# A change to a kernel

A Trainium2 kernel in raw Bass. Each change is traced through the code before it is run; then its result is given, and at the end why.

## The inputs

From the reference program:

~~~python
kernel_name = 'mk_seq_postln_d2_jaxref_r8_17a64d'
~~~

The reference program's inputs, by name, type and shape:

~~~text
L0_attn_x: float32 [8, 512, 128]
L0_attn_Wk: float32 [128, 128]
L0_attn_Wq: float32 [128, 128]
L0_attn_Wv: float32 [128, 128]
L0_attn_Wo: float32 [128, 128]
L0_attn_bo: float32 [128]
L0_attn_kln_g: float32 [8]
L0_attn_kln_b: float32 [8]
L0_attn_qln_g: float32 [8]
L0_attn_qln_b: float32 [8]
L0_ffn_gamma_x: float32 [128]
L0_ffn_gamma_slot: float32 [128]
L0_ffn_slot_embeds: float32 [8, 64, 128]
L0_ffn_w1: float32 [128, 512]
L0_ffn_w2: float32 [512, 128]
L1_attn_Wq: float32 [128, 128]
L1_attn_Wk: float32 [128, 128]
L1_attn_Wv: float32 [128, 128]
L1_attn_Wb: float32 [128, 16]
L1_attn_Wo: float32 [128, 128]
L1_attn_ln1: float32 [128]
L1_attn_ln2: float32 [128]
L1_attn_Wg: float32 [128, 512]
L1_attn_Wu: float32 [128, 512]
L1_attn_Wd: float32 [512, 128]
L1_ffn_w1_w: float32 [512, 128]
L1_ffn_w1_s: float32 [512]
L1_ffn_w2_w: float32 [512, 128]
L1_ffn_w2_s: float32 [512]
L1_ffn_h1_w: float32 [512, 512]
L1_ffn_h1_s: float32 [512]
L1_ffn_h2_w: float32 [512, 512]
L1_ffn_h2_s: float32 [512]
L1_ffn_w3_w: float32 [128, 512]
L1_ffn_w3_s: float32 [128]
~~~

## The kernel

This version passes the check below. Parts that the changes do not touch are left out, as marked.

~~~python
from contextlib import ExitStack
import numpy as np
import concourse.bass as bass
from concourse import mybir
F32 = mybir.dt.float32
F32R = mybir.dt.float32r
BF16 = mybir.dt.bfloat16
I32 = mybir.dt.int32
ALU = mybir.AluOpType
ACT = mybir.ActivationFunctionType
X = mybir.AxisListType.X
P = 128
B, S, D = 8, 512, 128
NT = S // P
NH, HD = 16, 8
NG = NH // 4
NE, NS = 8, 64
N = NE * NS
# ... lines 19 to 26 left out
QUARTER = NC // 4
X_LATE = 19
# ... lines 29 to 33 left out
LN_EPS = 1e-5
# ... lines 35 to 37 left out
RSQRT_SCALE = 64.0 / 9
CREDIT = 1
class Handoff:
# ... lines 41 to 52 left out
    def filled(self, use, i):
        return i * len(self.order) + self.order.index(use) + 1
    def emptied(self, use, i):
        return i * self.total[self.engine[use]] + self.ordinal[use]
# ... lines 57 to 65 left out
class Ring:
# ... lines 67 to 72 left out
    def wait_free(self, pe, use, now, before):
        k = [u for _, u in self.seq].index(use)
        for part, index in ((self.seq[:k], now), (self.seq, before)):
            for h, u in reversed(part):
                if h in index and self.place[u] == self.place[use]:
                    pe.wait_ge(h.taken[h.engine[u]], CREDIT + h.emptied(u, index[h]))
                    return
class Order:
    def __init__(self, eng, done, per, i, first):
        self.eng, self.sem, self.base, self.n, self.first, self.per = eng, done, i * per, 0, first, per
        self.between = None
    def mark(self, ins):
        ins.then_inc(self.sem, 1)
        self.n += 1
    def settle(self):
        self.eng.wait_ge(self.sem, self.first + self.base + self.n)
    def complete(self):
        if self.between:
            self.between()
        self.settle()
    def step(self, ins):
        self.mark(ins)
        self.complete()
    def end(self, name):
        assert self.n == self.per, (name, self.n, self.per)
def build(nc, A, out, taps=None):
    ctx = ExitStack()
    with ctx:
        def sb(name, shape, dt=F32):
            return ctx.enter_context(nc.sbuf_tensor(name, shape, dt))
        def sem(name):
            return ctx.enter_context(nc.semaphore(name))
        ps = ctx.enter_context(nc.psum_tensor("ps", [P, 8, 512], F32))
        q_rep = nc.dram_tensor("q_rep", (NH, 4, HD, S), F32, kind="Internal").ap()
        k_rep = nc.dram_tensor("k_rep", (NH, 4, HD, S), F32, kind="Internal").ap()
        proj_d = nc.dram_tensor("proj_d", (B, 3, N2, P, TS), F32, kind="Internal").ap()
# ... lines 109 to 115 stand in the diff
        mask_qk = sb("mask_qk", [P, P], BF16)
        w_qkv = sb("w_qkv", [P, 3 * D])
        w_out = sb("w_out", [P, D])
        bias_o = sb("bias_o", [P, D])
        qk_gb = sb("qk_gb", [P, 4])
        slot_T = sb("slot_T", [P, N])
        gamma_x = sb("gamma_x", [P, 1])
        gamma_s = sb("gamma_s", [P, 1])
# ... lines 124 to 126 left out
        w_mix = sb("w_mix", [P, QW])
        w_o1 = sb("w_o1", [P, D])
        ln12 = sb("ln12", [P, 2])
        late = sb("late", [P, 14 * HID])
# ... lines 131 to 136 stand in the diff
        kr = sb("kr", [P, NG, S], F32R)
        hilo = sb("hilo", [P, 2, 2, S], F32R)
        class Carve:
            def __init__(self, at=0, of=arena):
                self.at, self.of = at, of
            def take(self, *shape):
                n = int(np.prod(shape))
                ap = self.of[:, self.at:self.at + n]
                self.at += n
                assert self.at <= self.of.shape[1], self.at
                if len(shape) == 2:
                    return ap.rearrange("p (a b) -> p a b", a=shape[0])
                if len(shape) == 3:
                    return ap.rearrange("p (a b c) -> p a b c", a=shape[0], b=shape[1])
                if len(shape) == 4:
                    return ap.rearrange("p (a b c d) -> p a b c d", a=shape[0], b=shape[1], c=shape[2])
                assert len(shape) == 1
                return ap
# ... lines 155 to 194 left out
        xT = c1.take(S)
        act_T = c1.take(S)
        qk = c1.take(NT, 2 * D)
        qk_var = c1.take(P)
        qk_r = c1.take(P)
        qk_t = c1.take(P)
        v_new = c1.take(NT, D)
# ... lines 202 to 204 left out
        prob_at = c1.at
# ... lines 206 to 226 left out
        qk_sq = c1.take(NT, 2 * D)
        qk_n = qk_sq
        heads_sq = qk_sq.rearrange("p t (w d) -> p (t w) d", d=HD)
        qk_T = c1.take(2, S)
        y_sq = c1.take(NT, D)
        y_moe = c1.take(NT, D)
        x1T = c1.take(S)
        x2T = c1.take(S)
        st_e = c1.take(8, NT)
        done_e = c1.take(4, D)
        proj = c1.take(3, S)
        beta_s = c1.take(S)[0:NH, :]
# ... lines 239 to 245 stand in the diff
        slot_n = c0.take(4)
# ... lines 247 to 252 stand in the diff
        x2t = [c2.take(4, D) for _ in range(2)]
        bn2 = c2.take(4, 6)
        bn4 = c2.take(4, 6)
        o_c = c2.take(HD, TS)
        assert c2.at <= prob_at
# ... lines 258 to 285 left out
        w_s = [c2.take(QUARTER * HD, CH, HD + 1) for _ in range(2)]
        k_u = [c2.take(QUARTER * HD, HD, CH + 1) for _ in range(2)]
        live = [tile[:, :, :, CH].rearrange("p (c v) d -> p c v d", v=HD) for tile in k_u]
        v_neg = [tile[:, :, :, HD].rearrange("p (c v) j -> p c v j", v=HD) for tile in w_s]
        st_both = slot_T[:, 256:256 + 64].rearrange("p (k a b) -> p k a b", k=2, a=8)
# ... lines 291 to 298 stand in the diff
        w_taken = sem("w_taken")
        w_final = sem("w_final")
# ... lines 301 to 303 left out
        x_loaded, xT_loaded = sem("x_loaded"), sem("xT_loaded")
        x_biased = sem("x_biased")
        f_ready, f_act, f_dve = sem("f_ready"), sem("f_act"), sem("f_dve")
# ... lines 307 to 311 left out
        qk_squared, qk_normed = sem("qk_squared"), sem("qk_normed")
        split_done, split_stored = sem("split_done"), [sem("q_split_stored"), sem("k_split_stored")]
        rep_loaded = [sem("rep_loaded_low"), sem("rep_loaded_high")]
        max_placed = [sem("max_placed_low"), sem("max_placed_high")]
        k_ready, k_dve = sem("k_ready"), sem("k_dve")
        s_ready, s_taken = sem("s_ready"), sem("s_taken")
        p_arrived, p_causal = sem("p_arrived"), sem("p_causal")
        p_ready, p_taken = sem("p_ready"), sem("p_taken")
# ... lines 320 to 325 left out
        v_placed, front_done = sem("v_placed"), sem("front_done")
# ... lines 327 to 347 left out
        setup_pool = sem("setup_pool")
        counted = [g_ready, g_act, tail_done, scan_done, w_placed, v_negated, f_ready, f_act, f_dve, pv_ready, pv_act, v_placed, front_done, x_loaded, xT_loaded, x_biased, t_ready, t_act, t_dve, n_ready, n_act, n_dve, moe_done, rec_done, qk_squared, qk_normed, split_done, *split_stored, *rep_loaded, *max_placed, k_ready, k_dve, s_ready, s_taken, p_ready, p_taken, p_causal, x1_ready, xr_ready, top_ready, inv_ready, x2_ready, proj_stored, x2_stored, m_ready, m_act, m_dve, pairs_made, l_squared, l_kb, norms_done, x2_added, h_done, a1_ready, a1_act, a1_dve, a2_ready, a2_act, a2_dve, gated1, gated2, qk_made, qkd_done, om_made, om_summed, ln3_done, ln4_done, hn_done, x3_ready, x4_ready, stored, dve_done, *sc_loaded, pre_loaded, pre_stored, wy_done, *x2_loaded, h_added, h_squared, o_stored, o_loaded, hist_kept, x1_done]
        F = Handoff(f_ready, {"act": f_act, "dve": f_dve}, [],
# ... lines 351 to 356 left out
        T = Handoff(t_ready, {"act": t_act, "dve": t_dve}, [],
# ... lines 358 to 391 left out
        NX = len(x_units)
        p_units = [(g, jt, pr) for g in range(NG) for jt in range(NT) for pr in range(2)]
# ... lines 394 to 445 left out
            return (p_mix_late, p_beta_late) if beside_last(b) else (p_mix, p_beta)
        def held(b):
# ... lines 448 to 453 stand in the diff
            return [(p.pairs[:, :, r * (r - 1) // 2:r * (r - 1) // 2 + r, :], kc[:, :, 0:r, :],
                     wc[:, :, r, 0:HD].unsqueeze(2).broadcast_to([P, NC, r, HD])) for r in range(1, CH)]
# ... lines 456 to 462 left out
        def _(sp):
            def load(dst, src, loaded=w_loaded, **kw):
                sp.dma_start(dst, src, **kw).then_inc(loaded, 16)
            def load_xT(b):
                sp.dma_start(xT, A["x_T"][b, :, :]).then_inc(xT_loaded, 16)
            def load_x(b, first=False):
                if not first:
                    sp.wait_ge(f_ready, CREDIT + F.filled(f"qkv{NT - 1}", b - 1))
                    load_xT(b)
                    sp.wait_ge(x_biased, CREDIT + b)
# ... lines 473 to 490 stand in the diff
            load(w_mix[:, 3 * D:], A["L1_attn_Wb"])
            load(ln12[:, 0:1], col("L1_attn_ln1"))
            load(ln12[:, 1:2], col("L1_attn_ln2"))
            load(e_w1, A["L0_ffn_w1"])
            load(e_w2, A["L0_ffn_w2"].rearrange("(c p) d -> p c d", p=P))
# ... lines 496 to 498 left out
            sp.wait_ge(setup_pool, 4)
# ... lines 500 to 502 left out
            def replicate(b):
                def store_part(j, c, part):
                    sp.dma_start((q_rep, k_rep)[j][:, c, :, :], hilo[:, j, part, :].bitcast(F32)).then_inc(split_stored[j], 16)
                sp.wait_ge(f_dve, CREDIT + F.emptied("qT", b))
                store_part(0, 0, 0)
                store_part(0, 1, 0)
# ... lines 509 to 523 stand in the diff
                        .then_inc(rep_loaded[half], 16)
            def place_maxima(b, h):
                sp.wait_ge((f_dve, k_dve)[h], CREDIT + (F.emptied("nm0", b), K.emptied("nm1", b))[h])
                for g in range(2 * h, 2 * h + 2):
                    rows = slice(4 * NT * (g % 2), 4 * NT * (g % 2) + 4 * NT)
                    sp.dma_start(qr[24:P:32, g, :].bitcast(F32), nm_T[h][rows, :]).then_inc(max_placed[h], 16)
# ... lines 530 to 542 left out
            def load_heads(b):
# ... lines 544 to 548 left out
                else:
                    sp.wait_ge(p_ready, CREDIT + B * len(p_units))
# ... lines 551 to 560 left out
            def turn(b, kept, tail, x):
# ... lines 562 to 569 left out
                    store_x2(tail)
                place_maxima(b + 1, 0)
                if x is not None:
# ... lines 573 to 581 stand in the diff
            turn(1, None, None, 3)
            turn(2, None, 0, 4)
            turn(3, None, 1, 5)
# ... lines 585 to 628 left out
            def step(t, mlp, done, h):
                if mlp is not None:
                    turn_o(mlp, mlp == 0)
                if 2 <= t + 1 < N2:
                    load_tile(t + 1, 1 - h)
                if done is not None:
                    store_x4(done)
                if mlp is not None and t + 1 < N2:
                    sp.wait_ge(a1_dve, CREDIT + A1.emptied("fo", mlp))
                    load_x2(t + 1, 1 - h)
            sp.wait_ge(pre_stored, CREDIT + (B - 3) * 16)
            sp.wait_ge(last_stored, 16)
            for t in range(2):
                sp.dma_start(sc[t][0:P - 2 * NH, :], scan_d[t, 0:B - 2, :, :].rearrange("b h w -> (b h) w")).then_inc(sc_loaded[t], 16)
            store_x2(B - 1)
            def keep(b, cols, loaded):
                for t in range(2):
                    sp.dma_start(sc[t][b * NH:(b + 1) * NH, cols], heads_of(b).out[t * NH:(t + 1) * NH, cols]).then_inc(loaded[t], 16)
# ... lines 647 to 673 left out
            sp.wait_ge(half_applied, 2)
            sp.dma_start(out_rows[0, :, bass.ds((N2 - 1) * TS, TS), :].rearrange("j t d -> t j d"), x4[0:TS, :, :]) \
                .then_inc(stored, 16)
            sp.wait_ge(stored, CREDIT + N2 * 32)
        @block.gpsimd
        def _(g):
            g.memset(ident[:, :], 0.0).then_inc(setup_pool, 1)
            g.memset(mask_qk[:, :], 0.0).then_inc(setup_pool, 1)
            g.memset(ones_zeros[:, 0, :], 0.0).then_inc(setup_pool, 1)
            g.memset(ones_zeros[:, 1, :], 1.0).then_inc(setup_pool, 1)
            g.wait_ge(setup_pool, 4)
            g.affine_select(out=ident[:, :], in_=ident[:, :], compare_op=ALU.not_equal, fill=1.0,
                            base=0, pattern=[[-1, P]], channel_multiplier=1).then_inc(setup_pool, 1)
            g.affine_select(out=mask_qk[:, :], in_=mask_qk[:, :], compare_op=ALU.is_ge, fill=MASK,
# ... lines 688 to 694 stand in the diff
                g.wait_ge(f_act, CREDIT + F.emptied(f"qkv{NT - 1}", b))
                g.wait_ge(qk_normed, CREDIT + b)
                g.tensor_tensor(qk_sq, qk, qk, ALU.mult).then_inc(qk_squared, 1)
            def low_part(b, j):
                g.wait_ge(f_dve, CREDIT + F.emptied(("qT", "kT")[j], b))
                g.tensor_tensor(hilo[:, j, 1, :], qk_T[:, j, :], hilo[:, j, 0, :].bitcast(F32), ALU.subtract) \
                    .then_inc(split_done, 1)
            def place_v(b):
                g.wait_ge(pv_ready, CREDIT + b * len(V.order))
                g.tensor_tensor(v_aug[:, :, :, 0:HD], v_new.rearrange("p t (h d) -> p t h d", d=HD),
                                v_aug[:, :, :, HD:HD + 1].broadcast_to([P, NT, NH, HD]), ALU.mult).then_inc(v_placed, 1)
# ... lines 706 to 711 left out
            def causal(b, gg, jt):
                g.wait_ge(p_taken, CREDIT + b * len(p_units) + gg * PU + 2 * jt + 2)
                g.sem_inc(p_arrived, 1)
# ... lines 715 to 717 left out
            def squares_heads(b, front):
                mix, _ = mix_of(b)
# ... lines 720 to 723 left out
                if front is not None:
                    g.wait_ge(f_ready, CREDIT + F.filled("kT", front))
# ... lines 726 to 749 left out
            def add_combined(b):
                g.wait_ge(t_act, CREDIT + T.emptied("mo", b))
                g.wait_ge(x1_ready, CREDIT + b + 1)
                g.tensor_tensor(y_moe, y_moe, x1, ALU.add).then_inc(moe_done, 1)
# ... lines 754 to 778 left out
            def last_slot():
                for gg in range(NG):
                    for jt in range(NT):
                        causal(B - 1, gg, jt)
                        if (gg, jt) == (0, 1):
                            squares_heads(B - 4, None)
# ... lines 785 to 793 stand in the diff
            slot(1, 0, 2, None)
            slot(2, 1, 3, None)
            with g.Fori(0, B - 4) as i:
                slot(i + 3, i + 2, i + 4, i)
            last_slot()
            def out_products(t, h, q, x3_first):
                cs = slice(q * QUARTER, (q + 1) * QUARTER)
                half, hs = q // 2, slice(q % 2 * QUARTER, (q % 2 + 1) * QUARTER)
# ... lines 802 to 823 left out
            def normalise_h(t, h):
                g.wait_ge(h_done, CREDIT + (t + 1) * DVE_H)
                g.tensor_tensor(hn, h1, st_h[:, 3, :].unsqueeze(2).broadcast_to([P, 4, D]), ALU.mult).then_inc(hn_done, 1)
                g.tensor_tensor(x2t[h], x2t[h], h1, ALU.add).then_inc(x2_added, 1)
            def step(scan, mlp, last, h, ahead=None, gated=0, x3_at=3):
                if last is not None:
                    for c in range(gated, HC):
                        gate_ab(last, c)
                if ahead is not None:
                    out_products(scan, h, 0, False)
                if mlp is not None:
                    normalise_h(mlp, 1 - h)
                    for c in range(HC):
                        gate_gu(mlp, c)
                if scan is not None:
                    if ahead is None:
                        out_products(scan, h, 0, False)
                    out_products(scan, h, 1, x3_at == 1)
                    out_products(scan, h, 2, ahead is not None)
                    if ahead is not None:
                        gate_ab(ahead, 0)
                        gate_ab(ahead, 1)
                    out_products(scan, h, 3, True)
# ... lines 847 to 857 left out
        def _(pe):
            def turn_weights(bank, srcs):
                for k, src in enumerate(srcs):
                    last = pe.transpose(ps[:, bank, k * P:(k + 1) * P], src, ident[:, :])
                return last
            def turn_mlp_weights():
                pe.wait_ge(raw_loaded, 4 * 16)
                for j, job in enumerate(s_jobs):
# ... lines 866 to 871 left out
                    turn_weights(j % 4, job).then_inc(w_ready, 1)
                pe.wait_ge(w_taken, len(s_jobs))
            def fill(use, turn):
                ring.wait_free(pe, use, *turn)
                return ps[:, ring.bank(use), :]
            def transposes(use, turn, srcs):
                bank = fill(use, turn)
                for k, src in enumerate(srcs):
                    last = pe.transpose(bank[0:src.shape[1], k * P:(k + 1) * P], src, ident[:, :])
                return last
            def project_qkv(b, turn, t):
                pe.wait_ge(xT_loaded, CREDIT + (b + 1) * 16)
                pe.matmul(fill(f"qkv{t}", turn)[:, 0:3 * D], xT[:, t * P:(t + 1) * P], w_qkv[:, :],
                          start=True, stop=True).then_inc(f_ready, 1)
            def transpose_qk(b, turn, j):
                if j == 0:
                    pe.wait_ge(qk_normed, CREDIT + b + 1)
                transposes(("qT", "kT")[j], turn, [qk_n[:, t, j * D:(j + 1) * D] for t in range(NT)]).then_inc(f_ready, 1)
# ... lines 890 to 896 stand in the diff
                if use in beside:
                    ring.wait_free(pe, use, *turn)
# ... lines 899 to 912 left out
            def idle_matmuls(n, bank=6):
                for _ in range(n):
                    pe.matmul(ps[:, bank, :], ident_b[:, :], mask_qk[:, :].unsqueeze(1).broadcast_to([P, 4, P]),
                              start=True, stop=True)
            def transpose_maxima(b, turn, h):
                pe.wait_ge(s_taken, CREDIT + b * NX + (h + 1) * (NX // 2))
                transposes(f"nm{h}", turn, [neg_max[:, 8 * h:8 * h + 8, :].rearrange("p h t -> p (h t)")]) \
                    .then_inc((f_ready, k_ready)[h], 1)
            def scores(b, gg, jt, turn):
                for k in range(gg * PU + 2 * jt, gg * PU + 2 * jt + 2):
                    if k == PU + 3:
                        idle_matmuls(2, ring.bank("nm1"))
                    _, _, pr = p_units[k]
# ... lines 926 to 931 left out
                    last.then_inc(p_ready, 1)
            def products(b, gg, jt):
# ... lines 934 to 937 left out
                pe.wait_ge(p_causal, CREDIT + b * NG * NT + gg * NT + jt + 1)
# ... lines 939 to 1021 left out
            def slot(b, moe, front, tail, before, last=False):
# ... lines 1023 to 1174 left out
                filled = moe is not None
                for end, piece in zip(UNITS_TO, pieces):
# ... lines 1177 to 1185 left out
                    elif filled and front is not None:
                        idle_matmuls(2)
                maxima_to(X_LATE)
                if front is not None and not filled:
# ... lines 1190 to 1214 stand in the diff
            now = slot(2, 1, 3, 0, now)
            with pe.Fori(0, B - 4) as i:
                slot(i + 3, i + 2, i + 4, i + 1, {N1: i + 2, K: i + 2, XE: i + 2, AS: i + 2, T: i + 1, F: i + 3, XL: i + 3, G: i})
            turn = slot(B - 1, B - 2, None, B - 3,
                        {N1: B - 2, K: B - 2, XE: B - 2, AS: B - 2, T: B - 3, F: B - 1, XL: B - 1, G: B - 4}, True)
# ... lines 1220 to 1227 left out
            def late_slot_logits(c):
                pe.matmul(late_bank(f"M{c}"), slot_T[:, c * P:(c + 1) * P], x1T, start=True, stop=True).then_inc(m_ready, 1)
            def late_token_logits(t):
                pe.matmul(late_bank(f"L{t}"), x1T[:, t * P:(t + 1) * P], slot_T[:, :], start=True, stop=True).then_inc(m_ready, 1)
# ... lines 1232 to 1254 left out
            pe.wait_ge(p_taken, CREDIT + B * len(p_units))
# ... lines 1256 to 1475 left out
        def _(act):
# ... lines 1477 to 1483 left out
            def take(R, use, b, dst, src, func=ACT.Copy, **kw):
                act.wait_ge(R.ready, CREDIT + R.filled(use, 0 if R is TL else b))
                bank = bank_of(R, use, b)
                return act.activation(dst, src(ps[:, bank, :]), func, **kw)
            def take_qkv(b, t):
                if t == 0:
                    act.wait_ge(qk_normed, CREDIT + b)
                    act.wait_ge(v_placed, CREDIT + b)
                take(F, f"qkv{t}", b, qk[:, t, :], lambda p: p[:, 0:2 * D])
                act.activation(v_new[:, t, :], ps[:, ring.bank(f"qkv{t}"), 2 * D:3 * D], ACT.Copy).then_inc(f_act, 1)
# ... lines 1494 to 1511 left out
            def take_logits(b, n, t):
                j, dst = {"L": (0, comb), "M": (1, disp_T)}[n]
                R, _ = moe_of(b)
# ... lines 1515 to 1517 left out
            def take_combine(b, t):
                R, _ = moe_of(b)
                take(R, f"cT{t}", b, comb_T[:, :, t * P:(t + 1) * P],
                     lambda p: p.rearrange("p (c s) -> p c s", c=4)).then_inc(R.taken["act"], 1)
            def take_gathered(b):
                R, _ = moe_of(b)
                act.wait_ge(inv_ready, CREDIT + b + 1)
                for c in range(4):
                    r = take(R, "sn", b, slots_n[:, c, :], lambda p: p[:, c * P:(c + 1) * P], ACT.Identity,
                             scale=z_inv[:, 1, c:c + 1])
                r.then_inc(R.taken["act"], 1)
            def take_slots(b):
                R, _ = moe_of(b)
                take(R, "slots", b, slots, lambda p: p, ACT.Identity, scale=gamma_x[:, 0:1]).then_inc(R.taken["act"], 1)
            def take_hidden(b, c):
                R, _ = moe_of(b)
                take(R, f"h{c}", b, (h_T if R is T else h_T_late)[:, c, :], lambda p: p, ACT.Gelu).then_inc(R.taken["act"], 1)
            def take_expert_out(b):
                R, _ = moe_of(b)
                take(R, "pr", b, done_e, lambda p: p.rearrange("p (c s) -> p c s", c=4)).then_inc(R.taken["act"], 1)
            def take_combined(b):
                act.wait_ge(inv_ready, CREDIT + b + 1)
                act.wait_ge(tail_done, CREDIT + b * DVE_TAIL)
                for t in range(NT):
                    r = take(T, "mo", b, y_moe[:, t, :], lambda p: p[:, t * D:(t + 1) * D], ACT.Identity,
                             scale=z_inv[:, 0, t:t + 1])
# ... lines 1544 to 1555 left out
            def slot(b, moe, front, tail, last=False):
# ... lines 1557 to 1616 left out
                    take_expert_out(moe)
                if b is not None:
                    act.activation(warm[:, :], ident[:, 0:1], ACT.Exp)
# ... lines 1620 to 1627 stand in the diff
            slot(2, 1, 3, 0)
            with act.Fori(0, B - 4) as i:
                slot(i + 3, i + 2, i + 4, i + 1)
# ... lines 1631 to 1639 left out
            def square_heads(b):
                act.wait_ge(norms_done, CREDIT + b * DVE_NORMS)
                mix, _ = mix_of(b)
                act.activation(heads_sq.rearrange("p (w t) d -> p w t d", w=2),
                               mix[:, 0:2 * HD, :].rearrange("p (w d) t -> p w t d", w=2), ACT.Square).then_inc(l_squared, 1)
# ... lines 1645 to 1838 left out
        def _(v):
            def rsqrt_steps(o, y, x, t):
                yield o.mark(v.tensor_scalar(y.bitcast(I32), x.bitcast(I32), -0.5, RSQRT_SEED, ALU.mult, ALU.add))
                yield o.mark(v.tensor_tensor(t, y, y, ALU.mult))
                yield o.mark(v.scalar_tensor_tensor(t, t, -0.5, x, ALU.mult, ALU.mult))
                yield o.mark(v.scalar_tensor_tensor(y, t, 1.5, y, ALU.add, ALU.mult))
                yield o.mark(v.tensor_tensor(t, y, y, ALU.mult))
                yield o.mark(v.tensor_tensor(t, t, x, ALU.mult))
                yield o.mark(v.scalar_tensor_tensor(t, t, -10.0 / 3, t, ALU.add, ALU.mult))
                yield o.mark(v.scalar_tensor_tensor(y, t, 5.0, y, ALU.add, ALU.mult))
            def rsqrt(o, y, x, t):
                for _ in rsqrt_steps(o, y, x, t):
                    o.complete()
# ... lines 1852 to 1869 left out
            def apply(o, dst, y, s, root):
                for t in range(NT):
                    r = v.tensor_scalar(dst[:, t, :], y[:, t, :], s[:, 0, t:t + 1], root[:, t:t + 1], ALU.subtract, ALU.mult)
                    if t < NT - 1:
                        o.mark(r)
                return r
# ... lines 1876 to 1905 stand in the diff
            def arrived(R, use, b):
                v.wait_ge(R.ready, CREDIT + R.filled(use, 0 if R is TL else b))
                return ps[:, bank_of(R, use, b), :]
# ... lines 1909 to 1915 stand in the diff
                v.tensor_tensor(qk_n.rearrange("p t (g d) -> p (t g) d", d=HD),
                                qk.rearrange("p t (g d) -> p (t g) d", d=HD),
                                qk_r.unsqueeze(2).broadcast_to([P, P, HD]), ALU.mult).then_inc(qk_normed, 1)
# ... lines 1919 to 1927 stand in the diff
                r.then_inc(f_dve, 1)
            def maximum(b, use):
                k = int(use[1:])
                it, pr, gs = x_units[k]
                v.wait_ge(s_ready, CREDIT + b * NX + k + 1)
# ... lines 1933 to 1935 left out
                v.tensor_reduce(heads[:, 2 * pr:2 * pr + 2, gs[0]:gs[-1] + 1],
                                ps[:, at:at + 2, 0:len(gs) * w].rearrange("p q (n w) -> p q n w", w=w),
                                X, ALU.max, negate=True).then_inc(s_taken, 1)
            def take_maxima(b, h):
                v.wait_ge(max_placed[h], CREDIT + b * 32)
                v.tensor_copy(nm_T[h].bitcast(F32R), arrived((F, K)[h], f"nm{h}", b)[0:2 * NH, 0:P]) \
                    .then_inc((f_dve, k_dve)[h], 1)
# ... lines 1943 to 1965 left out
            def top(b, n, t):
                R, _ = moe_of(b)
                v.tensor_reduce(neg_top[:, "LM".index(n), t:t + 1], arrived(R, f"{n}{t}", b), X, ALU.max, negate=True) \
                    .then_inc(top_ready, 1)
            def take_dispatch(b, c):
                R, _ = moe_of(b)
# ... lines 1972 to 2077 left out
            def advance(o, steps, n):
                for _ in range(n):
                    o.settle()
                    if next(steps, o) is o:
                        return
# ... lines 2083 to 2212 left out
            def border_tokens(fold):
# ... lines 2214 to 2260 left out
                advance(*fold_of(last), DVE_WY + 1)
                scale_queries(last)
                for _ in score_products(last):
# ... lines 2264 to 2277 stand in the diff
            slot(3, 2, 4, 1, 0, None)
            with v.Fori(0, B - 5) as i:
                slot(i + 4, i + 3, i + 5, i + 2, i + 1, i)
# ... lines 2281 to 2284 left out
            v.wait_ge(setup_dve, DVE_SETUP + 1)
            def arrived2(H, use, t):
                v.wait_ge(H.ready, CREDIT + H.filled(use, t))
                return ps[:, ring2.bank(use), :]
            def scan(t, h, o):
                v.wait_ge(sc_loaded[h], CREDIT + (t - h) * 16 + 48)
                kt = s_kd[h].rearrange("p d (c j) -> p c d j", j=CH)
                for c in range(NC):
                    half, at = c // QUARTER % 2, c % QUARTER
# ... lines 2294 to 2310 left out
            def sum_out(t, half, r):
                if half == 0:
                    v.wait_ge(o_stored, CREDIT + t * 16)
                v.wait_ge(om_made, CREDIT + t * 8 + 4 * half + r + 1)
# ... lines 2315 to 2317 left out
            def residual_h(t, h, meanwhile):
                v.wait_ge(x2_loaded[h], CREDIT + (t - h) * 16 + 32)
                v.tensor_tensor(h1, arrived2(A1, "wo", t).rearrange("p (b d) -> p b d", d=D), x2t[h], ALU.add).then_inc(h_added, 1)
# ... lines 2321 to 2325 left out
            def roots(t, which):
# ... lines 2327 to 2415 left out
            step(None, 7, 5, 0)
            step(None, None, 6, 1)
# ... lines 2418 to 2426 stand in the diff
DVE_WY = 9
DVE_SCAN = 4 * NC
# ... lines 2429 to 2433 left out
def kernel(**inputs):
    import concourse.bacc as bacc
    from concourse.bass_utils import run_bass_kernel_spmd
    nc = bacc.Bacc("TRN2", target_bir_lowering=False, num_devices=1)
# ... lines 2438 to 2443 stand in the diff
        args[name] = nc.dram_tensor(f"in_{name}", a.shape, mybir.dt.from_np(a.dtype), kind="ExternalInput").ap()
    shape, dtype = _OUTS[0]
    out = nc.dram_tensor("out_0", shape, mybir.dt.from_np(np.dtype(dtype)), kind="ExternalOutput").ap()
# ... lines 2447 to 2449 left out
~~~

## The check

Each version is built for the chip and then run in the instruction-level simulator with its race detector on. The run must end, and the outputs must be finite and agree with the reference within bounds. A version can fail by a data race, a semaphore race, a deadlock, NaN or inf, wrong values, a read of memory that it has not written, or a refusal by the build. The simulator fills memory that was never written with NaN and refuses most reads of bytes that still belong to an earlier tile.

## Change 1, to the kernel above

~~~diff
--- before.py
+++ after.py
@@ -109,7 +109,6 @@
         beta_d = nc.dram_tensor("beta_d", (B, N2, NH, TS), F32, kind="Internal").ap()
         scan_d = nc.dram_tensor("scan_d", (N2, B, NH, SCW), F32, kind="Internal").ap()
         o_d = nc.dram_tensor("o_d", (B, P, TS), F32, kind="Internal").ap()
-        gb_d = nc.dram_tensor("gb_d", (4, NH, HD), F32, kind="Internal").ap()
         x2_d = nc.dram_tensor("x2_d", (B, NT, P, D), F32, kind="Internal").ap()
         ident = sb("ident", [P, P])
         ident_b = sb("ident_b", [P, P], BF16)
@@ -131,6 +130,7 @@
         f_s = sb("f_s", [P, 4, HC])
         f_s3 = sb("f_s3", [P, 1])
         warm = sb("warm", [P, 1])
+        blank = sb("blank", [P, P], BF16)
         ARENA = 36736
         arena = sb("arena", [P, ARENA])
         qr = sb("qr", [P, NG, S], F32R)
@@ -239,7 +239,6 @@
         p_beta_late = c1.take(TS)
         nm_T = [c1.take(P)[0:2 * NH, :], x2T[0:2 * NH, 0:P]]
         c0 = Carve(moe_at)
-        raw_w = c0.take(4, P)
         raw_slot = c0.take(4, P)
         centre = c0.take(2 * NH)
         slot_sq = c0.take(4, P)
@@ -247,6 +246,13 @@
         slot_r = c0.take(4)
         slot_t = c0.take(4)
         ones_zeros = c0.take(2, S)
+        rows_of = c0.take(2 * HD)
+        copy_of = c0.take(4)
+        sign = c0.take(2)
+        low_gb = c0.take(4)
+        low_of = [qk_T[:, 0, :], qk_T[:, 1, :], act_T, x1T]
+        four_fold = Carve(prob_at).take(2 * NG, NT, P)
+        high_of = [hilo[:, k // 2, k % 2, :] for k in range(4)]
         c2 = Carve()
         sc = [c2.take(SCW) for _ in range(2)]
         s_wu, s_kd, s_qc, s_qkd = zip(*(parts(tile) for tile in sc))
@@ -291,8 +297,10 @@
         st_h, st4 = st_both[:, 0], st_both[:, 1]
         st3 = slot_T[:, 320:352].rearrange("p (a b) -> p a b", a=8)
         w_att, w_gb, w_first = sem("w_att"), sem("w_gb"), sem("w_first")
-        att_turned, slot_turned, att_taken, slot_taken = (
-            sem("att_turned"), sem("slot_turned"), sem("att_taken"), sem("slot_taken"))
+        slot_turned, att_taken, slot_taken = sem("slot_turned"), sem("att_taken"), sem("slot_taken")
+        blanked, gb_scaled = sem("blanked"), sem("gb_scaled")
+        tile_squared, tile_summed, qk_taken, scaled_four = sem("tile_squared"), sem("tile_summed"), sem("qk_taken"), sem("scaled_four")
+        parts_made, high_made, spread_ready, first_placed = sem("parts_made"), sem("high_made"), sem("spread_ready"), sem("first_placed")
         w_loaded = sem("w_loaded")
         consts = sem("consts")
         w_ready = sem("w_ready")
@@ -448,6 +456,8 @@
             return b - 1 if isinstance(b, int) and b >= B - 2 else b
         by_time = lambda mix, j: mix[:, j * HD:(j + 1) * HD, :].rearrange("p d t -> p t d")
         along = lambda r: r.unsqueeze(2).broadcast_to([P, TS, HD])
+        spread_order = [(0, 0, 4), (0, 1, 5), (1, 0, 7), (1, 1, 0), (0, 2, 4), (1, 2, 5), (0, 3, 7), (1, 3, 4)]
+        by_vector = (1,)
         def pair_rows(p):
             kc = p.kc.rearrange("p (c j) d -> p c j d", j=CH)
             wc = p.wu.rearrange("p (c j) w -> p c j w", j=CH)
@@ -473,18 +483,15 @@
                 sp.dma_start(xb, A["L0_attn_x"][bass.ds(b, 1), :, :].rearrange("o (t p) d -> p (o t) d", p=P)) \
                     .then_inc(x_loaded, 16)
             col = lambda n: A[n].rearrange("(d o) -> d o", o=1)
-            for j, n in enumerate(("Wq", "Wk", "Wv", "Wo")):
-                load(raw_w[:, j, :], A[f"L0_attn_{n}"], w_att)
+            load(w_qkv[:, :], A["qkv_T"], w_att)
             load_xT(0)
+            load(qk_gb[:, :], A["qk_rows"], w_gb)
             load_x(0, True)
-            for j, n in enumerate(("qln_g", "qln_b", "kln_g", "kln_b")):
-                load(gb_d[j, :, :], A[f"L0_attn_{n}"].partition_broadcast(NH), w_gb)
             load(raw_slot, A["L0_ffn_slot_embeds"].rearrange("e t d -> (e t) d").rearrange("(c p) d -> p c d", p=P), w_first)
             load(gamma_x[:, :], col("L0_ffn_gamma_x"), w_first)
             load(gamma_s[:, :], col("L0_ffn_gamma_slot"), w_first)
             load(bias_o[:, :], A["L0_attn_bo"].partition_broadcast(P), w_first)
-            sp.wait_ge(w_gb, 4 * 16)
-            load(qk_gb[:, :], gb_d.rearrange("j h d -> (h d) j"), w_first, allow_slow_non_contiguous=True)
+            load(w_out[:, :], A["out_T"])
             load(f_s3[:, :], col("L1_ffn_w3_s"))
             for j, n in enumerate(("Wq", "Wk", "Wv")):
                 load(w_mix[:, j * D:(j + 1) * D], A[f"L1_attn_{n}"])
@@ -509,15 +516,14 @@
                 sp.wait_ge(f_dve, CREDIT + F.emptied("kT", b))
                 store_part(1, 0, 0)
                 store_part(1, 2, 0)
-                sp.wait_ge(split_done, CREDIT + 2 * b + 1)
+                sp.wait_ge(split_done, CREDIT + 2 * b - 1)
                 store_part(0, 2, 1)
-                sp.wait_ge(split_done, CREDIT + 2 * b + 2)
+                sp.wait_ge(split_done, CREDIT + 2 * b)
                 store_part(1, 1, 1)
             def load_half(b, half):
-                if b > 0:
-                    sp.wait_ge(p_ready, CREDIT + (b - 1) * len(p_units) + (half + 1) * (len(p_units) // 2))
+                sp.wait_ge(p_ready, CREDIT + (b - 1) * len(p_units) + (half + 1) * (len(p_units) // 2))
                 for j, dst in enumerate((qr, kr)):
-                    sp.wait_ge(split_stored[j], CREDIT + (b + 1) * 48)
+                    sp.wait_ge(split_stored[j], CREDIT + b * 48)
                     gs = slice(2 * half, 2 * half + 2)
                     sp.dma_start(dst[:, gs, :].bitcast(F32),
                                  (q_rep, k_rep)[j].rearrange("(g h) c d t -> (h c d) g t", g=NG)[:, gs, :]) \
@@ -573,9 +579,6 @@
                     load_x(x)
                 if tail is not None:
                     load_heads(tail)
-            replicate(0)
-            load_half(0, 0)
-            load_half(0, 1)
             load_x(1)
             place_maxima(0, 0)
             turn(0, None, None, 2)
@@ -688,7 +691,7 @@
                             base=0, pattern=[[-1, P]], channel_multiplier=1).then_inc(setup_pool, 1)
             g.wait_ge(setup_pool, 6)
             g.tensor_copy(ident_b[:, :], ident[:, :]).then_inc(setup_pool, 1)
-            for x in counted:
+            for x in counted[2::3]:
                 g.sem_inc(x, CREDIT)
             g.memset(v_aug, 1.0).then_inc(setup_pool, 1)
             def squares(b):
@@ -785,9 +788,8 @@
                 squares_heads(B - 3, None)
             g.wait_ge(setup_pool, 8)
             g.wait_ge(w_first, W_FIRST * 16)
-            squares(0)
-            low_part(0, 0)
-            low_part(0, 1)
+            g.wait_ge(first_placed, 2 * NG)
+            g.wait_ge(f_act, CREDIT + F.emptied(f"qkv{NT - 1}", 0))
             place_v(0)
             add_bias(0, True)
             slot(0, None, 1, None)
@@ -890,7 +892,10 @@
             def scores_for_maxima(b, use, turn):
                 k = int(use[1:])
                 if k in (0, NX // 2):
-                    pe.wait_ge(rep_loaded[k * 2 // NX], CREDIT + (b + 1) * 32)
+                    if isinstance(b, int) and b == 0:
+                        pe.wait_ge(first_placed, NG * (1 + k * 2 // NX))
+                    else:
+                        pe.wait_ge(rep_loaded[k * 2 // NX], CREDIT + b * 32)
                 it, pr, gs = x_units[k]
                 pairs.wait_free(pe, use, *turn)
                 at = pairs.bank(use)
@@ -1190,25 +1195,44 @@
                     idle_matmuls(4)
                 return now
             first = ({F: 0, XL: 0}, {})
+            def blank_matmuls(n):
+                for _ in range(n):
+                    pe.matmul(ps[:, 6, :], blank[:, :], blank[:, :].unsqueeze(1).broadcast_to([P, 4, P]), start=True, stop=True)
+            pe.wait_ge(blanked, 1)
+            blank_matmuls(7)
             pe.wait_ge(setup_pool, 7)
-            pe.wait_ge(w_att, 4 * 16)
-            turn_weights(6, [raw_w[:, j, :] for j in range(4)]).then_inc(att_turned, 1)
             pe.wait_ge(att_taken, 1)
+            pe.wait_ge(xT_loaded, CREDIT + 16)
             for t in range(NT):
-                project_qkv(0, first, t)
-            pe.wait_ge(w_final, 1)
-            turn_weights(6, [raw_slot[:, j, :] for j in range(4)]).then_inc(slot_turned, 1)
-            transpose_qk(0, first, 0)
-            transpose_qk(0, first, 1)
-            pe.wait_ge(slot_taken, 1)
-            idle_matmuls(38)
-            pe.wait_ge(split_stored[1], CREDIT + 48)
-            idle_matmuls(12)
+                pe.matmul(ps[:, t, 0:3 * D], xT[:, t * P:(t + 1) * P], w_qkv[:, :], start=True, stop=True).then_inc(f_ready, 1)
+            blank_matmuls(10)
+            def spread_heads(i):
+                j, g, bank = spread_order[i]
+                if i < 7:
+                    pe.wait_ge(scaled_four, i + 1)
+                else:
+                    pe.wait_ge(qk_normed, CREDIT + 1)
+                if i == 3:
+                    pe.wait_ge(f_act, CREDIT + F.emptied(f"qkv{NT - 1}", 0))
+                if i >= 4:
+                    pe.wait_ge(first_placed, (1, 2, 3, 5)[i - 4])
+                for t in range(NT):
+                    r = pe.transpose(ps[:, bank, t * P:(t + 1) * P], four_fold[:, i, t, :], ident[:, :])
+                r.then_inc(spread_ready if i < 6 else f_ready, 1)
+            for i in range(4):
+                spread_heads(i)
+            blank_matmuls(8)
             for k in range(X_LATE):
                 idle_matmuls(2)
                 scores_for_maxima(0, f"x{k}", first)
+                if 1 <= k < 5:
+                    spread_heads(3 + k)
                 if k == NM_AT:
                     transpose_maxima(0, first, 0)
+                if k == X_LATE - 3:
+                    pe.wait_ge(w_final, 1)
+                    turn_weights(6, [raw_slot[:, j, :] for j in range(4)]).then_inc(slot_turned, 1)
+            pe.wait_ge(slot_taken, 1)
             now = slot(0, None, 1, None, first[0])
             pe.wait_ge(w_final, 2)
             now = slot(1, 0, 2, None, now)
@@ -1620,8 +1644,31 @@
                     take_x1(b)
                 if moe is not None:
                     take_combined(moe)
+            for x in counted[1::3]:
+                act.sem_inc(x, CREDIT)
+            act.wait_ge(setup_pool, 6)
+            act.activation(warm[:, :], ident[:, 0:1], ACT.Exp)
             for t in range(NT):
-                take_qkv(0, t)
+                act.wait_ge(f_ready, CREDIT + F.filled(f"qkv{t}", 0))
+                act.activation(qk_sq[:, t, :], ps[:, t, 0:2 * D], ACT.Square).then_inc(tile_squared, 1)
+            for t in range(NT):
+                r = act.activation(qk[:, t, :], ps[:, t, 0:2 * D], ACT.Copy)
+            r.then_inc(qk_taken, 1)
+            for t in range(NT):
+                act.activation(v_new[:, t, :], ps[:, t, 2 * D:3 * D], ACT.Copy).then_inc(f_act, 1)
+            act.wait_ge(gb_scaled, 1)
+            for i, (j, g, bank) in enumerate(spread_order):
+                if i in by_vector:
+                    continue
+                if i < 6:
+                    act.wait_ge(spread_ready, i + 1)
+                else:
+                    act.wait_ge(f_ready, CREDIT + F.filled(("qT", "kT")[j], 0))
+                if i >= 4:
+                    act.wait_ge(first_placed, i - 3)
+                for dst, gb in ((high_of[i % 4], qk_gb), (low_of[i % 4], low_gb)):
+                    act.activation(dst, ps[:, bank, :], ACT.Identity, scale=gb[:, 2 * j:2 * j + 1],
+                                   bias=gb[:, 2 * j + 1:2 * j + 2]).then_inc(parts_made, 1)
             act.wait_ge(setup_pool, 8)
             slot(0, None, 1, None)
             slot(1, 0, 2, None)
@@ -1876,30 +1923,72 @@
             def scaled(dst, y, s, n):
                 return v.tensor_tensor(dst, y, s.unsqueeze(2).broadcast_to([P, n, D]), ALU.mult)
             def centre_weights(o):
-                v.wait_ge(att_turned, 1)
-                o.step(v.tensor_reduce(centre, ps[:, 6, 0:2 * D].rearrange("p (g d) -> p g d", d=HD), X, ALU.add))
+                v.wait_ge(w_att, 16)
+                qk_w = w_qkv[:, 0:2 * D].rearrange("p (g d) -> p g d", d=HD)
+                o.step(v.tensor_reduce(centre, qk_w, X, ALU.add))
                 o.step(v.tensor_scalar(centre, centre, -1.0 / HD, None, ALU.mult))
-                o.step(v.tensor_tensor(w_qkv[:, 0:2 * D].rearrange("p (g d) -> p g d", d=HD),
-                                       ps[:, 6, 0:2 * D].rearrange("p (g d) -> p g d", d=HD),
-                                       centre.unsqueeze(2).broadcast_to([P, 2 * NH, HD]), ALU.add))
-                o.step(v.tensor_copy(w_qkv[:, 2 * D:3 * D], ps[:, 6, 2 * D:3 * D]))
-                v.tensor_copy(w_out[:, :], ps[:, 6, 3 * D:4 * D]).then_inc(att_taken, 1)
+                v.tensor_tensor(qk_w, qk_w, centre.unsqueeze(2).broadcast_to([P, 2 * NH, HD]), ALU.add).then_inc(att_taken, 1)
+            def make_signs(o):
+                v.wait_ge(setup_pool, 6)
+                o.step(v.tensor_reduce(rows_of, ident[:, :].rearrange("p (n d) -> p n d", d=HD), X, ALU.add))
+                o.step(v.tensor_reduce(copy_of, rows_of.rearrange("p (q c) -> p c q", c=4), X, ALU.add))
+                o.step(v.tensor_tensor(sign, copy_of[:, 0:1].broadcast_to([P, 2]), copy_of[:, 1:3], ALU.add))
+                o.mark(v.tensor_tensor(sign[:, 0:1], sign[:, 0:1], copy_of[:, 2:3], ALU.subtract))
+                o.mark(v.tensor_tensor(sign[:, 1:2], sign[:, 1:2], copy_of[:, 1:2], ALU.subtract))
+                v.wait_ge(w_gb, 16)
+                o.step(v.tensor_scalar(qk_gb[:, :], qk_gb[:, :], float(D) ** -0.25, None, ALU.mult))
+                o.mark(v.tensor_scalar(low_gb[:, 0:2], qk_gb[:, 0:2], copy_of[:, 2:3], None, ALU.mult))
+                o.step(v.tensor_scalar(low_gb[:, 2:4], qk_gb[:, 2:4], copy_of[:, 1:2], None, ALU.mult))
+                v.tensor_tensor(low_gb[:, 3:4], low_gb[:, 3:4], copy_of[:, 3:4], ALU.add).then_inc(gb_scaled, 1)
+            def first_norms():
+                o = Order(v, front_done, DVE_FRONT, 0, CREDIT)
+                for t in range(NT):
+                    v.wait_ge(tile_squared, t + 1)
+                    r = v.tensor_reduce(qk_var[:, t * 2 * NH:(t + 1) * 2 * NH], qk_sq[:, t, :].rearrange("p (g d) -> p g d", d=HD),
+                                        X, ALU.add)
+                    if t < NT - 1:
+                        r.then_inc(tile_summed, 1)
+                o.mark(r)
+                v.wait_ge(tile_summed, NT - 1)
+                o.settle()
+                o.step(v.tensor_scalar(qk_var, qk_var, RSQRT_SCALE / HD, RSQRT_SCALE * LN_EPS, ALU.mult, ALU.add))
+                rsqrt(o, qk_r, qk_var, qk_t)
+                v.wait_ge(qk_taken, 1)
+                o.end('DVE_FRONT')
+            def scale_four(i):
+                j, g, _ = spread_order[i]
+                q = 4 * HD * g + j * D
+                roots = qk_r.rearrange("p (t n) -> p t n", t=NT)[:, :, q // HD:q // HD + 4]
+                for t in range(NT):
+                    r = v.tensor_tensor(four_fold[:, i, t, :].rearrange("p (q c d) -> p q c d", c=4, d=HD),
+                                        qk[:, t, q:q + 4 * HD].rearrange("p (q d) -> p q d", d=HD).unsqueeze(2).broadcast_to([P, 4, 4, HD]),
+                                        roots[:, t, :].unsqueeze(2).unsqueeze(3).broadcast_to([P, 4, 4, HD]), ALU.mult)
+                r.then_inc(scaled_four if i < 7 else qk_normed, 1)
+            def place_heads(i):
+                j, g, bank = spread_order[i]
+                if i in by_vector:
+                    v.wait_ge(spread_ready, i + 1)
+                    for dst, gb in ((high_of[i % 4], qk_gb), (low_of[i % 4], low_gb)):
+                        v.tensor_scalar(dst, ps[:, bank, :], gb[:, 2 * j:2 * j + 1], gb[:, 2 * j + 1:2 * j + 2],
+                                        ALU.mult, ALU.add).then_inc(high_made, 1)
+                    v.wait_ge(high_made, 2 * by_vector.index(i) + 2)
+                else:
+                    v.wait_ge(parts_made, 2 * sum(n not in by_vector for n in range(i + 1)))
+                v.scalar_tensor_tensor((qr, kr)[j][:, g, :], high_of[i % 4].bitcast(F32), sign[:, j:j + 1], low_of[i % 4],
+                                       ALU.mult, ALU.add).then_inc(first_placed, 1)
             def norm_slots(o):
                 v.wait_ge(w_first, W_FIRST * 16)
-                o.step(v.tensor_tensor(slot_sq, raw_slot, raw_slot, ALU.mult))
-                o.step(v.tensor_reduce(slot_n, slot_sq, X, ALU.add))
-                o.step(v.tensor_scalar(slot_n, slot_n, 1e-24, RSQRT_SCALE, ALU.max, ALU.mult))
-                rsqrt(o, slot_r, slot_n, slot_t)
-                o.step(v.tensor_scalar(slot_r, slot_r, float(D) ** 0.5, None, ALU.mult))
-                o.step(scaled(raw_slot, raw_slot, slot_r, 4))
-                o.step(v.tensor_tensor(gamma_s[:, :], gamma_s[:, :], gamma_x[:, :], ALU.mult))
-                v.tensor_scalar(qk_gb[:, :], qk_gb[:, :], float(D) ** -0.25, None, ALU.mult).then_inc(w_final, 1)
+                yield o.mark(v.tensor_tensor(slot_sq, raw_slot, raw_slot, ALU.mult))
+                yield o.mark(v.tensor_reduce(slot_n, slot_sq, X, ALU.add))
+                yield o.mark(v.tensor_scalar(slot_n, slot_n, 1e-24, RSQRT_SCALE, ALU.max, ALU.mult))
+                yield from rsqrt_steps(o, slot_r, slot_n, slot_t)
+                yield o.mark(v.tensor_scalar(slot_r, slot_r, float(D) ** 0.5, None, ALU.mult))
+                yield o.mark(scaled(raw_slot, raw_slot, slot_r, 4))
+                v.tensor_tensor(gamma_s[:, :], gamma_s[:, :], gamma_x[:, :], ALU.mult).then_inc(w_final, 1)
             def finish_weights(o):
                 v.wait_ge(slot_turned, 1)
+                v.wait_ge(w_final, 1)
                 v.tensor_scalar(slot_T[:, :], ps[:, 6, :], gamma_s[:, 0:1], None, ALU.mult).then_inc(slot_taken, 1)
-                v.wait_ge(w_final, 1)
-                take_qk_T(0, 0)
-                take_qk_T(0, 1)
                 v.wait_ge(w_loaded, W_REST * 16)
                 v.tensor_scalar(w_mix[:, :], w_mix[:, :], ln12[:, 0:1], None, ALU.mult).then_inc(w_final, 1)
                 o.end('DVE_SETUP')
@@ -1909,7 +1998,7 @@
             def norms(b, between=None):
                 o = Order(v, front_done, DVE_FRONT, b, CREDIT)
                 o.between = between
-                v.wait_ge(qk_squared, CREDIT + b + 1)
+                v.wait_ge(qk_squared, CREDIT + b)
                 o.step(v.tensor_reduce(qk_var, qk_sq.rearrange("p t (g d) -> p (t g) d", d=HD), X, ALU.add))
                 o.step(v.tensor_scalar(qk_var, qk_var, RSQRT_SCALE / HD, RSQRT_SCALE * LN_EPS, ALU.mult, ALU.add))
                 rsqrt(o, qk_r, qk_var, qk_t)
@@ -1919,9 +2008,9 @@
                 o.end('DVE_FRONT')
             def take_qk_T(b, j):
                 if j == 0:
-                    v.wait_ge(split_done, CREDIT + 2 * b)
+                    v.wait_ge(split_done, CREDIT + 2 * b - 2)
                     for stored_all in split_stored:
-                        v.wait_ge(stored_all, CREDIT + b * 48)
+                        v.wait_ge(stored_all, CREDIT + b * 48 - 48)
                 for dst in (qk_T[:, j, :], hilo[:, j, 0, :]):
                     r = v.tensor_scalar(dst, arrived(F, ("qT", "kT")[j], b), qk_gb[:, 2 * j:2 * j + 1],
                                         qk_gb[:, 2 * j + 1:2 * j + 2], ALU.mult, ALU.add)
@@ -2264,14 +2353,34 @@
                     pass
                 sum_scores(last)
             o = Order(v, setup_dve, DVE_SETUP, 0, 0)
+            v.memset(blank[:, :], 0.0).then_inc(blanked, 1)
+            for x in counted[0::3]:
+                v.sem_inc(x, CREDIT)
             centre_weights(o)
-            norm_slots(o)
-            norms(0)
-            finish_weights(o)
+            make_signs(o)
+            first_norms()
+            for i in range(4):
+                scale_four(i)
+            for i in range(4):
+                place_heads(i)
+            scale_four(4)
+            scale_four(5)
+            slots_normed = norm_slots(o)
             for k in range(X_LATE):
                 maximum(0, f"x{k}")
+                if k < 2:
+                    scale_four(6 + k)
+                if 2 <= k < 6:
+                    place_heads(k + 2)
+                if k == 6:
+                    v.wait_ge(first_placed, 2 * NG)
+                    v.sem_inc(f_dve, 2)
                 if k == NM_AT:
                     take_maxima(0, 0)
+                if k == X_LATE - 2:
+                    finish_weights(o)
+                if k >= 2:
+                    advance(o, slots_normed, 1)
             slot(0, None, 1, None, None, None)
             slot(1, 0, 2, None, None, None)
             slot(2, 1, 3, 0, None, None)
@@ -2418,9 +2527,9 @@
             norm_last(N2 - 1, 1)
 Q_TURNED, K_TURNED = (1, 3), (2, 0)
 AT_Y, AT_H_FIRST, AT_H, AT_X, AT_S, AT_FIRST = 4, 21, 26, 54, 60, 44
-W_FIRST = 5
-W_REST = 1 + 4 + 2 + 2 + 1 + 4
-DVE_SETUP = 18
+W_FIRST = 4
+W_REST = 1 + 1 + 4 + 2 + 2 + 1 + 4
+DVE_SETUP = 23
 DVE_FRONT = 10
 DVE_TAIL = 27
 DVE1 = 24
@@ -2438,6 +2547,9 @@
     arrays, args = {}, {}
     laid = dict(inputs)
     laid["x_T"] = np.swapaxes(np.asarray(inputs["L0_attn_x"]), 1, 2)
+    laid["qkv_T"] = np.concatenate([np.asarray(inputs[f"L0_attn_{n}"]).T for n in ("Wq", "Wk", "Wv")], axis=1)
+    laid["out_T"] = np.asarray(inputs["L0_attn_Wo"]).T
+    laid["qk_rows"] = np.stack([np.tile(np.asarray(inputs[f"L0_attn_{n}"]), NH) for n in ("qln_g", "qln_b", "kln_g", "kln_b")], axis=1)
     for name, value in laid.items():
         a = np.ascontiguousarray(value)
         arrays[f"in_{name}"] = a
~~~

### Trace

1. Hunks in order.
 - `gb_d` and `raw_w` go. `blank`, `rows_of`, `copy_of`, `sign`, `low_gb`, `four_fold`, `low_of` and `high_of` arrive.
 - `att_turned` goes. About ten first-batch semaphores arrive.
 - `spread_order` uses banks 4,5,7,0,4,5,7,4, and `by_vector=(1,)`.
 - SP loads `qkv_T`, `qk_rows` and `out_T`. The `replicate(0)` and `load_half(0,·)` calls go, and the counts for split and store drop by one batch.
 - Credits are split: Pool `counted[2::3]`, Scalar `[1::3]`, Vector `[0::3]`.
 - Pool drops `squares(0)` and `low_part(0,·)`.
 - PE gains blank matmuls in bank 6, direct qkv in banks 0-3, `spread_heads`, and the slot transpose moved into the maxima loop.
 - Scalar gains squares, copies and head parts. Vector gains `make_signs`, `first_norms`, `scale_four`, `place_heads` and a generator `norm_slots`.
 - `W_FIRST`, `W_REST` and `DVE_SETUP` change. The host adds three arrays.

2. Constants. `W_FIRST` counts `raw_slot`, `gamma_x`, `gamma_s` and `bias_o`, which is 4. `W_REST` gains `out_T`. For `DVE_SETUP`, `centre_weights` makes 2 steps, `make_signs` 3+2+1+1+1 = 8, and `norm_slots` 3+8+2 = 13. The total is 23. `DVE_FRONT`: one mark, one step and 8 root steps make 10. All agree.

3. Does the sign algebra rebuild the four copies? `sign[0]` = copy0+copy1−copy2, and q's low coefficients are masked by copy2, so copy 2 gives full − high, the low part. For k the low part is in copy 1. Copy 3 has sign 0, with low 0 for q and 1 for k through `low_gb[:, 3:4]`. That matches `store_part(0, 2, 1)` and `store_part(1, 1, 1)`. Each dependent operation is settled before the next. The algebra holds.

4. Do the spread banks get overwritten early? Banks 0-3 hold qkv; i=3 writes bank 0 after `f_act` reaches the fourth take. i=4 reuses bank 4 after `first_placed` 1, i=5 bank 5 after 2, i=6 bank 7 after 3, and i=7 bank 4 after 5, when i=4 is placed. On Scalar, `high_of[i % 4]` is rewritten after `first_placed >= i - 3`. Vector's i=1 waits `high_made` 2. These close.

5. Are the `f_ready` counts right? PE adds 4 for qkv, then i=6 and i=7 add the qT and kT steps, then nm0. The Vector credit for `f_ready` (index 6) precedes `att_taken`, on which PE waits before its first increment. At k=6 Vector adds 2 to `f_dve` in place of the two omitted takes, after `first_placed` 8. The counts agree.

6. Are all credits ordered before other increments? `f_dve` (8) and `xT_loaded` (14) are Pool's. PE waits `xT_loaded >= CREDIT + 16`, which needs Pool's 1, so Pool's indices up to 14 are ordered. `s_ready` is index 35, also Pool's, and comes later. PE's `setup_pool` 7 is met by the copy before the credits; setup_pool 8 is awaited by Scalar and Pool only after this stretch. In the printed lines, Vector's wait for `CREDIT + 0 + 1` on `s_ready` could be met by PE's first two increments, without Pool's credit. This ordering gap is possible, though on an ordinary schedule Pool's short list is finished well before the first score. It stays open as a secondary risk.

7. Bank 6, first user. `blank_matmuls(7)` and `blank_matmuls(10)` write it, as do the 2 `idle_matmuls` of each trip, since `idle_matmuls(n, bank=6)`. `centre_weights` now reads `w_qkv` in SBUF rather than bank 6, so the early trips only overwrite scratch.

8. Bank 6, slot transpose. `X_LATE = 19`, so `if k == X_LATE - 3` fires at k=16: PE waits `w_final` 1, then `turn_weights(6, ...)` fills `ps[:, 6, 0:512]` and raises `slot_turned`. Can `w_final` be there? `advance(o, slots_normed, 1)` runs from k=2; the 13 yields are used by k=14 and the fourteenth call at k=15 issues the `gamma_s` product with `w_final`. Vector's k=15 needs only PE's x15, so there is no deadlock.

9. What does PE do between `slot_turned` and `pe.wait_ge(slot_taken, 1)`? That wait is after the loop. Trips k=17 and k=18 remain, and each begins with an unconditional `idle_matmuls(2)`, which writes all 512 columns of `ps[:, 6, :]` with `start=True`. The removed code had turned the slots and waited `slot_taken` before its `idle_matmuls(38)`, so that separation is gone.

10. When does Vector read bank 6? `if k == X_LATE - 2` is k=17: after `maximum(0, "x17")`, `finish_weights` waits `slot_turned` 1 and `w_final` 1, then reads `ps[:, 6, :]` into `slot_T`.
 - x17 follows PE's k=17 idle matmuls in PE order, and the PSUM page of the Trainium skill says matmuls complete in program order. When Vector's wait on `s_ready` passes in the ordinary order, the transposed slots are already replaced by `ident_b` times the mask.
 - PE's k=18 idle matmuls come next, before k=18's `pairs.wait_free`. No wait ties them to Vector's read: `slot_taken` is raised by that read and PE awaits it only after k=18.

11. Does anything close this? `idle_matmuls` is printed whole and takes its default bank in the loop. The waits inside a score for x17 concern earlier units only, and none can depend on `finish_weights`, which follows `maximum` x17. So a PE write and a Vector read of the same bank and quadrants are unordered. The same PSUM page says such an overlap is a bank collision with wrong data, and that the hardware does not arbitrate.

12. Weighing. The bank 6 fault has two faces: the k=17 matmuls destroy the transposed slots on the ordinary schedule, so wrong values would follow, and the k=18 matmuls race with Vector's read. With the race detector on, the race is met during the run, before any comparison. The `s_ready` credit is an earlier but less certain hazard. The forecast is a data race on PSUM bank 6.

Verdict before the run: it fails with a data race (chance of passing: 6 in 100).

### Result

The version failed with a semaphore race.

~~~text
SemaphoreRace: DVE (I-8144) waits for semaphore $156 s_ready >= 2, which can be met by Pool (I-547) (incremented it to 1), PE (I-1548) (incremented it to 2) and also by PE (I-1548) (incremented it to 2), PE (I-1556) (incremented it to 3): on hardware the wait may pass after either.
~~~

## Trying a fix

Step 6: Vector's wait for `s_ready` >= 2 takes Pool's credit (I-547) plus PE's I-1548, or PE's I-1548 and I-1556. PE must await `setup_pool` 8, raised after the credits. Steps 9 and 10 name a second fault: the last two trips must leave bank 6 alone.

~~~diff
--- before.py
+++ after.py
@@ -1223,6 +1223,8 @@
                 spread_heads(i)
             blank_matmuls(8)
+            pe.wait_ge(setup_pool, 8)
             for k in range(X_LATE):
-                idle_matmuls(2)
+                if k <= X_LATE - 3:
+                    idle_matmuls(2)
                 scores_for_maxima(0, f"x{k}", first)
                 if 1 <= k < 5:
~~~

Pool raises `setup_pool` to 8 after its credits and waits there only for its own setup, so every score follows the `s_ready` credit and no cycle arises. The Scalar and Vector credits already reach PE through `f_act` and `att_taken`. Trips 17 and 18 no longer write bank 6, so the slots survive until `slot_taken`. No count changes. The remaining risk is a hidden overlap of `four_fold` or a spread bank, or another unordered count in left-out lines. Chance of passing: 75 in 100.

The patched version passed the check.

The run confirms that the two edits together pass the check; the patched version was not run on a chip. Neither was run alone, so the bank 6 guard is not proven. The patch cures the fault by order. It gives up scores that start before Pool's `v_aug` memset, and the idle matmuls of trips 17 and 18. "PE must await" is too strong: a wait for `setup_pool` 8 on Vector before its first maximum would also put the credit before the wait, though that was not run.

## Why change 1 failed

An increment that a wait does not count is safe when it is ordered after the wait, or after the increments that the wait counted. Here the wait for 2 may count Pool's credit and I-1548. I-1556 is then ordered neither after the wait nor after the credit, so it can stand in for the credit, as the message reports. Before the change, `norms(0)` waited `qk_squared` at `CREDIT + b + 1`. Pool's `squares(0)` raised it after every credit, which ordered Vector behind them. PE in turn waited in `transpose_qk` for Vector's `qk_normed`, so its scores came after the credits too. The change dropped `norms(0)` and `squares(0)`, and nothing on PE's new path waits for the later Pool credits.

By the code's arithmetic a late credit only raises the PE count needed: any value that meets the wait includes x0. So only the checker objects to this one.

The trace in hindsight. Step 6 reached the exact wait, then played it down because "Pool's short list is finished well before the first score". That assumed the checker judges by likely timing. In the reported run Pool did come first, "incremented it to 1", and the version still failed: missing order was enough.

Step 12 therefore ranked wrongly. The wait is trip k=0, while the bank 6 fault begins at k=17, so the run stopped before it.

Steps 8 to 10 recount correctly, but no run showed that fault. The patched version does not have it: the idle matmuls stop after k=16, and the turned slots stay in bank 6 until Vector reads them.

To carry over. When initial semaphore credits are split among engines, or a startup wait is removed, check each `wait_ge` on a credited semaphore: an increment that it does not count is safe when it is ordered after the wait or after all those that it counts. A chain of waits that puts the credit before the other engine's first increment is enough. A credit that is merely likely to run early is not.
